# Shorter Pool path for the x2 step in the scan, plus reordered normalisation copies on ScalarE

A Trainium2 kernel in raw Bass, reviewed for correctness before it was run.

## The reference

~~~python
import numpy as np
import jax
import jax.numpy as jnp
def _softmax(x, axis=-1):
    return jax.nn.softmax(x, axis=axis)
def _gelu(x):
    return jax.nn.gelu(x, approximate=True)
def _silu(x):
    return jax.nn.silu(x)
def _sigmoid(x):
    return jax.nn.sigmoid(x)
def _layernorm(x, axis=-1, eps=1e-05):
    m = jnp.mean(x, axis=axis, keepdims=True)
    v = jnp.var(x, axis=axis, keepdims=True)
    return (x - m) / jnp.sqrt(v + eps)
def _scatter_add(tgt, idx, src, axis=0):
    return tgt.at[idx].add(src)
def _segment_sum(src, seg, n):
    return jax.ops.segment_sum(src, seg, n)
kernel_name = 'mk_cond_resid_d4_seqx_r4_6d897b'
def setup_inputs(seed: int=0):
    np.random.seed(seed)
    _w = jnp.asarray
    def _rec_inputs():
        import jax
        import jax.numpy as jnp
        _rk = jax.random.key(seed)
        x = 8.748e-05 + 1 * jax.random.normal(jax.random.fold_in(_rk, 1), (4, 512, 512), jnp.float32)
        _lenS = 512 - jax.random.randint(jax.random.fold_in(_rk, 7), (4,), 0, max(1, 512 // 4) + 1, jnp.int32)
        _lenS2 = 512 - jax.random.randint(jax.random.fold_in(_rk, 8), (4,), 0, max(1, 512 // 4) + 1, jnp.int32)
        fside_BxSx1_0 = -0.00499425 + 1.0058 * jax.random.normal(jax.random.fold_in(_rk, 11), (4, 512, 1), jnp.float32)
        cond_2048 = 0.00513981 + 1.0024 * jax.random.normal(jax.random.fold_in(_rk, 12), (4, 512), jnp.float32)
        return (x, fside_BxSx1_0, cond_2048)
    x, fside_BxSx1_0, cond_2048 = _rec_inputs()
    def _L0_cond_setup():
        import jax, jax.numpy as jnp
        import numpy as np
        G, N, K = (16, 512, 5120)
        key = jax.random.key(seed)
        k1, k2, k3 = jax.random.split(key, 3)
        return {'emb_s': jax.random.normal(k1, (G, N, 1), dtype=jnp.float32), 'emb_t': jax.random.normal(k2, (G, 1, N), dtype=jnp.float32), 'attention_weights': jax.random.normal(k3, (G, N, N), dtype=jnp.float32), 'k': K}
    _L0_cond_all = _L0_cond_setup()
    _L0_cond_in = {k: v for k, v in _L0_cond_all.items() if k in ()}
    del _L0_cond_all
    def _L1_cond_setup():
        import jax, jax.numpy as jnp
        import numpy as np
        HEADS = 16
        EPS = 1e-06
        def _rms_norm(x, g):
            xf = x.astype(jnp.float32)
            y = xf * jax.lax.rsqrt(jnp.mean(xf * xf, axis=-1, keepdims=True) + EPS)
            return y.astype(x.dtype) * g
        key = jax.random.key(seed)
        ks = jax.random.split(key, 6)
        b, n, dim, emb_dim = (4, 512, 512, 512)
        d_head = dim // HEADS
        return {'x': jax.random.normal(ks[0], (b, n, dim), jnp.float32), 'emb': jax.random.normal(ks[1], (b, 1, emb_dim), jnp.float32), 'W_emb': jax.random.normal(ks[2], (emb_dim, 2 * dim), jnp.float32) * emb_dim ** (-0.5), 'b_emb': jnp.zeros((2 * dim,), jnp.float32), 'g_norm': jnp.ones((dim,), jnp.float32), 'W_qkv': jax.random.normal(ks[3], (dim, 3 * dim), jnp.float32) * dim ** (-0.5), 'g_q': jnp.ones((d_head,), jnp.float32), 'g_k': jnp.ones((d_head,), jnp.float32), 'W_out': jax.random.normal(ks[4], (dim, dim), jnp.float32) * dim ** (-0.5)}
    _L1_cond_all = _L1_cond_setup()
    _L1_cond_in = {k: v for k, v in _L1_cond_all.items() if k in ('W_emb', 'b_emb', 'g_norm', 'W_qkv', 'g_q', 'g_k', 'W_out')}
    del _L1_cond_all
    def _L2_cond_setup():
        import jax, jax.numpy as jnp
        import numpy as np
        DT = 0.01
        EPSILON = 0.08
        ALPHA = 0.7
        BETA = 0.8
        CLAMP = 20.0
        B, T, N = (64, 128, 512)
        def _derivative(q, p, drive, coupling, bias):
            i_couple = jnp.tanh(q) @ coupling.T
            dq = q - q ** 3 / 3.0 - p + drive + i_couple + bias
            dp = EPSILON * (q + ALPHA - BETA * p)
            return (dq, dp)
        def _rk4_step(q, p, drive, coupling, bias):
            dq1, dp1 = _derivative(q, p, drive, coupling, bias)
            dq2, dp2 = _derivative(q + 0.5 * DT * dq1, p + 0.5 * DT * dp1, drive, coupling, bias)
            dq3, dp3 = _derivative(q + 0.5 * DT * dq2, p + 0.5 * DT * dp2, drive, coupling, bias)
            dq4, dp4 = _derivative(q + DT * dq3, p + DT * dp3, drive, coupling, bias)
            q_next = q + DT / 6.0 * (dq1 + 2 * dq2 + 2 * dq3 + dq4)
            p_next = p + DT / 6.0 * (dp1 + 2 * dp2 + 2 * dp3 + dp4)
            q_next = jnp.clip(q_next, -CLAMP, CLAMP)
            p_next = jnp.clip(p_next, -CLAMP, CLAMP)
            return (q_next, p_next)
        key = jax.random.key(seed)
        k1, k2, k3, k4 = jax.random.split(key, 4)
        return {'q0': jax.random.normal(k1, (B, N), dtype=jnp.float32), 'p0': jax.random.normal(k2, (B, N), dtype=jnp.float32), 'input_drive_seq': jax.random.normal(k3, (B, T, N), dtype=jnp.float32), 'coupling': jax.random.normal(k4, (N, N), dtype=jnp.float32) * 0.01, 'bias': jnp.zeros((N,), dtype=jnp.float32)}
    _L2_cond_all = _L2_cond_setup()
    _L2_cond_in = {k: v for k, v in _L2_cond_all.items() if k in ('coupling', 'bias')}
    del _L2_cond_all
    def _L3_cond_setup():
        import jax, jax.numpy as jnp
        import numpy as np
        B, T, D = (16, 128, 512)
        key = jax.random.key(seed)
        k0, k1, k2, k3 = jax.random.split(key, 4)
        scale = 1.0 / np.sqrt(D)
        return {'initial_state': jax.random.normal(k0, (B, D), jnp.float32), 'inputs': jax.random.normal(k1, (B, T, D), jnp.float32), 'W_ih': jax.random.normal(k2, (D, 3 * D), jnp.float32) * scale, 'W_hh': jax.random.normal(k3, (D, 3 * D), jnp.float32) * scale, 'b_ih': jnp.zeros((3 * D,), jnp.float32), 'b_hh': jnp.zeros((3 * D,), jnp.float32)}
    _L3_cond_all = _L3_cond_setup()
    _L3_cond_in = {k: v for k, v in _L3_cond_all.items() if k in ('W_ih', 'W_hh', 'b_ih', 'b_hh')}
    del _L3_cond_all
    return {'x': x, 'fside_BxSx1_0': fside_BxSx1_0, 'cond_2048': cond_2048, 'L1_cond_W_emb': _L1_cond_in['W_emb'], 'L1_cond_b_emb': _L1_cond_in['b_emb'], 'L1_cond_g_norm': _L1_cond_in['g_norm'], 'L1_cond_W_qkv': _L1_cond_in['W_qkv'], 'L1_cond_g_q': _L1_cond_in['g_q'], 'L1_cond_g_k': _L1_cond_in['g_k'], 'L1_cond_W_out': _L1_cond_in['W_out'], 'L2_cond_coupling': _L2_cond_in['coupling'], 'L2_cond_bias': _L2_cond_in['bias'], 'L3_cond_W_ih': _L3_cond_in['W_ih'], 'L3_cond_W_hh': _L3_cond_in['W_hh'], 'L3_cond_b_ih': _L3_cond_in['b_ih'], 'L3_cond_b_hh': _L3_cond_in['b_hh']}
def reference(x, fside_BxSx1_0, cond_2048, L1_cond_W_emb, L1_cond_b_emb, L1_cond_g_norm, L1_cond_W_qkv, L1_cond_g_q, L1_cond_g_k, L1_cond_W_out, L2_cond_coupling, L2_cond_bias, L3_cond_W_ih, L3_cond_W_hh, L3_cond_b_ih, L3_cond_b_hh):
    import jax
    import jax.numpy as jnp
    def _L0_cond_ref(emb_s, emb_t, attention_weights, k):
        import jax, jax.numpy as jnp
        import numpy as np
        G, N, K = (16, 512, 5120)
        g, n = (emb_s.shape[0], emb_s.shape[1])
        adj = emb_s * emb_t
        att = jax.nn.softmax(attention_weights, axis=-1) * (1.0 / np.sqrt(n).astype(np.float32))
        adj = adj * att
        diag = jnp.arange(n)
        adj = adj.at[:, diag, diag].set(-jnp.inf)
        flat = adj.reshape(g, n * n)
        _, idx = jax.lax.top_k(flat, k)
        rows = jnp.arange(g)[:, None]
        out = jnp.zeros((g, n * n), dtype=adj.dtype).at[rows, idx].set(1.0)
        return out.reshape(g, n, n)
    def _L1_cond_ref(x, emb, W_emb, b_emb, g_norm, W_qkv, g_q, g_k, W_out):
        import jax, jax.numpy as jnp
        import numpy as np
        HEADS = 16
        EPS = 1e-06
        def _rms_norm(x, g):
            xf = x.astype(jnp.float32)
            y = xf * jax.lax.rsqrt(jnp.mean(xf * xf, axis=-1, keepdims=True) + EPS)
            return y.astype(x.dtype) * g
        b, n, dim = x.shape
        h = HEADS
        d = dim // h
        scale_shift = emb @ W_emb + b_emb
        scale, shift = jnp.split(scale_shift, 2, axis=-1)
        xn = _rms_norm(x, g_norm) * (1.0 + scale) + shift
        qkv = xn @ W_qkv
        qkv = qkv.reshape(b, n, 3, h, d)
        q, k, v = jnp.moveaxis(qkv, 2, 0)
        q = jnp.swapaxes(q, 1, 2)
        k = jnp.swapaxes(k, 1, 2)
        v = jnp.swapaxes(v, 1, 2)
        q = _rms_norm(q, g_q)
        k = _rms_norm(k, g_k)
        logits = jnp.einsum('bhqd,bhkd->bhqk', q, k) * d ** (-0.5)
        attn = jax.nn.softmax(logits, axis=-1)
        o = jnp.einsum('bhqk,bhkd->bhqd', attn, v)
        o = jnp.swapaxes(o, 1, 2).reshape(b, n, dim)
        return o + o @ W_out
    def _L2_cond_ref(q0, p0, input_drive_seq, coupling, bias):
        import jax, jax.numpy as jnp
        import numpy as np
        DT = 0.01
        EPSILON = 0.08
        ALPHA = 0.7
        BETA = 0.8
        CLAMP = 20.0
        B, T, N = (64, 128, 512)
        def _derivative(q, p, drive, coupling, bias):
            i_couple = jnp.tanh(q) @ coupling.T
            dq = q - q ** 3 / 3.0 - p + drive + i_couple + bias
            dp = EPSILON * (q + ALPHA - BETA * p)
            return (dq, dp)
        def _rk4_step(q, p, drive, coupling, bias):
            dq1, dp1 = _derivative(q, p, drive, coupling, bias)
            dq2, dp2 = _derivative(q + 0.5 * DT * dq1, p + 0.5 * DT * dp1, drive, coupling, bias)
            dq3, dp3 = _derivative(q + 0.5 * DT * dq2, p + 0.5 * DT * dp2, drive, coupling, bias)
            dq4, dp4 = _derivative(q + DT * dq3, p + DT * dp3, drive, coupling, bias)
            q_next = q + DT / 6.0 * (dq1 + 2 * dq2 + 2 * dq3 + dq4)
            p_next = p + DT / 6.0 * (dp1 + 2 * dp2 + 2 * dp3 + dp4)
            q_next = jnp.clip(q_next, -CLAMP, CLAMP)
            p_next = jnp.clip(p_next, -CLAMP, CLAMP)
            return (q_next, p_next)
        drive_tbn = jnp.swapaxes(input_drive_seq, 0, 1)
        def scan_fn(carry, drive):
            q, p = carry
            q, p = _rk4_step(q, p, drive, coupling, bias)
            return ((q, p), q)
        (_, _), q_trace_tbn = jax.lax.scan(scan_fn, (q0, p0), drive_tbn)
        return jnp.swapaxes(q_trace_tbn, 0, 1)
    def _L3_cond_ref(initial_state, inputs, W_ih, W_hh, b_ih, b_hh):
        import jax, jax.numpy as jnp
        import numpy as np
        B, T, D = (16, 128, 512)
        def cell(h, x):
            gi = x @ W_ih + b_ih
            gh = h @ W_hh + b_hh
            i_r, i_z, i_n = jnp.split(gi, 3, axis=-1)
            h_r, h_z, h_n = jnp.split(gh, 3, axis=-1)
            r = jax.nn.sigmoid(i_r + h_r)
            z = jax.nn.sigmoid(i_z + h_z)
            n = jnp.tanh(i_n + r * h_n)
            h_new = (1.0 - z) * n + z * h
            return (h_new, h_new)
        xs = jnp.swapaxes(inputs, 0, 1)
        _, hs = jax.lax.scan(cell, initial_state, xs)
        return jnp.swapaxes(hs, 0, 1)
    x = x + _L0_cond_ref(fside_BxSx1_0, cond_2048[:, None, :], x, 5120)
    x = x + _L1_cond_ref(x, cond_2048[:, None, :], L1_cond_W_emb, L1_cond_b_emb, L1_cond_g_norm, L1_cond_W_qkv, L1_cond_g_q, L1_cond_g_k, L1_cond_W_out)
    x = x + _L2_cond_ref(cond_2048, cond_2048, x, L2_cond_coupling, L2_cond_bias)
    x = x + _L3_cond_ref(cond_2048, x, L3_cond_W_ih, L3_cond_W_hh, L3_cond_b_ih, L3_cond_b_hh)
    return x
_drawn_inputs = setup_inputs
def setup_inputs(seed=0):
    import zlib
    import numpy as np
    out = dict(_drawn_inputs(seed))
    spreads = {'L1_cond_b_emb': (0.0, 0.1),
     'L1_cond_g_norm': (1.0, 0.2),
     'L1_cond_g_q': (1.0, 0.6),
     'L1_cond_g_k': (1.0, 0.6),
     'L2_cond_bias': (0.0, 0.1),
     'L3_cond_b_ih': (0.0, 0.687),
     'L3_cond_b_hh': (0.0, 0.8)}
    factors = {}
    for name, (base, spread) in spreads.items():
        noise = np.random.default_rng([zlib.crc32(name.encode()), seed]).standard_normal(out[name].shape)
        drawn = base * np.exp(spread * noise) if base else spread * noise
        out[name] = jnp.asarray(drawn.astype(out[name].dtype))
    for name, factor in factors.items():
        out[name] = (out[name] * factor).astype(out[name].dtype)
    return out
~~~

## The kernel before

This version passed the check below.

Parts that the change does not touch are left out, as marked.

~~~python
from contextlib import ExitStack
import concourse.bass as bass
from concourse import mybir
F32 = mybir.dt.float32
F16 = mybir.dt.float16
BF16 = mybir.dt.bfloat16
I32 = mybir.dt.int32
ALU = mybir.AluOpType
ACT = mybir.ActivationFunctionType
AX_X = mybir.AxisListType.X
P = 128
NB, T, D = 4, 512, 512
KC = D // P
TC = T // P
NT = NB * TC
S16 = KC * NB
HEADS, DH = 16, 32
TOPK = 5120
DIAGONAL = -3.0e38
C_QKV, C_OUT, C_IH, C_HH, C_CPL, C_ALL = 0, 1536, 2048, 3584, 5120, 5632
W_PIECE = C_ALL // 4
DT, EPSILON, ALPHA, BETA, CLAMP = 0.01, 0.08, 0.7, 0.8, 20.0
C_STAGE = [0.5 * DT, 0.5 * DT, DT, DT / 6.0]
W_SCALE = 128.0
GB = 8
NG = T // GB
LAG = 2
GH_CUT = [0, 0, 32, 64, 96]
GI_CUT = [0, 0] + [min(96, 14 * k) for k in range(1, GB)]
CPL_EARLY = 16
PRE = 19
PRE_AT = [0, 5, 9, 13]
def mixed_scan_kernel(nc, x, side, condT, cond, W_emb, b_emb, g_norm, g_qk, W_all, bias_l2, b_gates, out, dbg=None):
    ctx = ExitStack()
    with ctx:
        def sb(name, shape, dt=F32):
            return ctx.enter_context(nc.sbuf_tensor(name, shape, dt))
        def sem(name):
            return ctx.enter_context(nc.semaphore(name))
        bank = [ctx.enter_context(nc.psum_tensor(f"bank{i}", [P, 512], F32)) for i in range(8)]
        R_X = sb("R_X", [P, 8192])
        R_A = sb("R_A", [P, 12288])
        R_B = sb("R_B", [P, 4096])
        R_T = sb("R_T", [P, (T + 1) * S16])
        R_H = sb("R_H", [P, 6144])
        W_Q = sb("W_Q", [P, 2, KC, 1536], F16)
        W_O = sb("W_O", [P, 2, KC, 512], F16)
        X = R_X[:, :].rearrange("p (b t d) -> p b t d", b=NB, t=TC)
        ADJ = R_A[:, 0:8192].rearrange("p (b t d) -> p b t d", b=NB, t=TC)
        ADJ_B = R_A[:, 0:8192].rearrange("p (b n) -> p b n", b=NB)
        TRUNC = R_A[:, 8192:12288].bitcast(BF16).rearrange("p (b n) -> p b n", b=NB)
        MASK = R_B[:, 0:2048].bitcast(F16).rearrange("p (u n) -> p u n", u=2)
        TB = R_B[:, 2048:4096].rearrange("p (b d) -> p b d", b=NB)
        STG = R_T[:, 0:2 * W_PIECE].rearrange("p (u n) -> p u n", u=2)
        HALF = R_T[:, 2 * W_PIECE:4 * W_PIECE].bitcast(F16).rearrange("p (u h n) -> p u h n", u=2, h=2)
        WE = R_H[:, 0:4096].rearrange("p (k n) -> p k n", k=KC)
        X1T = R_T[:, 0:T * 16].rearrange("p (t c b) -> p t c b", t=T, c=KC)
        X1F = R_T[:, 0:(T + 1) * 16].rearrange("p (t s) -> p t s", t=T + 1)
        W_HH = R_X[:, 0:6144].bitcast(F16).rearrange("p (h k n) -> p h k n", h=2, k=KC)
        W_CP = R_X[:, 6144:8192].bitcast(F16).rearrange("p (h k n) -> p h k n", h=2, k=KC)
        W_IH = R_A[:, 0:6144].bitcast(F16).rearrange("p (h k n) -> p h k n", h=2, k=KC)
        W16 = nc.dram_tensor("w16_scratch", (P, 2, KC, C_ALL), F16, kind="Internal").ap()
        W16F = W16.rearrange("p h k n -> p h (k n)")
        XN = R_H[:, 0:2048].bitcast(F16).rearrange("p (h k n) -> p h k n", h=2, k=KC)
        OTH = XN
        OT = R_H[:, 2048:4096].rearrange("p (c n) -> p c n", c=KC)
        XB = OT
        QKH = R_H[:, 4096:5120].bitcast(F16).rearrange("p (u h n) -> p u h n", u=2, h=2)
        xnf = R_H[:, 5120:6144].rearrange("p (u n) -> p u n", u=2)
        XH = R_B[:, 0:2048].rearrange("p (t d) -> p t d", t=TC)
        PT = R_B[:, :].rearrange("p (u k n) -> p u k n", u=2, k=KC)
        QS = R_A[:, 0:4096].bitcast(F16).rearrange("p (h n) -> p h n", h=HEADS)
        KS = R_A[:, 4096:8192].bitcast(F16).rearrange("p (h n) -> p h n", h=HEADS)
        V = R_A[:, 8192:12288].rearrange("p (t h e) -> p t h e", t=TC, h=HEADS)
        X1V = R_T[:, 0:T * S16].rearrange("p (t c b) -> p c b t", t=T, c=KC)
        sqf = sb("sqf", [P, 2, 512])
        sd = sb("sd", [P, 2, 512])
        qn = sb("qn", [P, 2, 512])
        ri = sd[:, 0, :]
        identf = sb("identf", [P, P])
        blk32 = sb("blk32", [P, P])
        ident16 = sb("ident16", [P, P], F16)
        ones16 = sb("ones16", [P, P], F16)
        M16 = sb("M16", [P, TC, 32], F16)
        sideT = sb("sideT", [P, NT])
        bemb = sb("bemb", [P, 8])
        gn = sb("gn", [P, KC])
        gqk = sb("gqk", [P, 2])
        gqs = sb("gqs", [P, 2])
        mod_a = sb("mod_a", [P, KC, NB])
        mod_b = sb("mod_b", [P, KC, NB])
        nmx = sb("nmx", [P, NT])
        esum = sb("esum", [P, NT])
        rsum = sb("rsum", [P, NT])
        rsc = sb("rsc", [P, NT])
        bitf = sb("bitf", [P, 32])
        biti = sb("biti", [P, 32], I32)
        key = sb("key", [P, NB], I32)
# ... lines 99 to 169 left out
        s_ol = sem("attention_lo")
        s_y = sem("out_projected")
        s_ye = sem("out_projection_read")
        s_x1 = sem("x1_ready")
        cT = sb("cT", [P, S16])
        bl2 = sb("bl2", [P, S16])
        bg24 = sb("bg24", [P, 24])
        BIASB = sb("BIASB", [P, 12, GB * NB])
        ones = sb("ones", [P, GB * NB])
        TT = sb("TT", [P, KC, 2, NB], F16)
        HH = sb("HH", [P, KC, 2, NB], F16)
        tf = sb("tf", [P, S16])
        sq = sb("sq", [P, S16])
        zc = sb("zc", [P, 32])
        dd = sb("dd", [P, 2, 32])
        dd6 = sb("dd6", [P, 2, 32])
        wa = sb("wa", [P, 32])
        wb = sb("wb", [P, 32])
        w4 = sb("w4", [P, 32])
        e1 = sb("e1", [P, 32])
        e2 = sb("e2", [P, 32])
        e3 = sb("e3", [P, 32])
        gq = sb("gq", [P, S16])
        gp = sb("gp", [P, S16])
        ncub = sb("ncub", [P, S16])
        base = sb("base", [P, S16])
        part = sb("part", [P, S16])
        XGn = sb("XGn", [P, KC, 2, GB, NB], F16)
        XGc = sb("XGc", [P, KC, 2, GB, NB], F16)
        gie = sb("gie", [P, 4, GB * NB])
        GIn = sd[:, 1, 0:384].rearrange("p (n c) -> p n c", n=12)
# ... lines 201 to 213 left out
        Z = sb("Z", [P, 128])
        QP = bank[0][:, 0:S16]
# ... lines 216 to 218 left out
        CPL = bank[1][:, 0:32].rearrange("p (h j b) -> p h j b", h=2, j=KC)
        GHN = bank[2][:, 0:64].rearrange("p (h n b) -> p h n b", h=2, n=8)
        GHZ = bank[5][:, 0:32].rearrange("p (h n b) -> p h n b", h=2, n=4)
        GI = [bank[i][:, 0:256].rearrange("p (n h c) -> p n h c", n=4, h=2) for i in (3, 4, 6)]
        def v4(a):
            return a.rearrange("p (c b) -> p c b", b=NB)
        s_prep = sem("scan_params_ready")
        s_wl = sem("scan_weights_loaded")
        s_q = sem("q_ready")
        s_qs = sem("q_stored")
        s_t1 = sem("tanh_hi_ready")
        s_tf = sem("tanh_ready")
        s_sq = sem("square_ready")
        s_t2 = sem("tanh_lo_ready")
        s_cp = sem("couple_ready")
        s_pre = sem("vec_pre")
        s_clip = sem("state_clipped")
        s_dd = sem("drive_ready")
        s_dsum = sem("drive_summed")
        s_x2 = sem("x2_ready")
        s_xh = sem("x2_hi_ready")
        s_xl = sem("x2_lo_ready")
        s_xg = sem("x2_group_ready")
        s_gim = sem("gi_matmuls_done")
        s_gie = sem("gi_half_summed")
        s_gin = sem("gi_next_ready")
        s_gic = sem("gi_current_ready")
        s_ghnr = sem("gh_nr_done")
        s_ghz = sem("gh_z_done")
        s_ones = sem("ones_ready")
        s_nr1 = sem("nr_half")
        s_nr = sem("nr_ready")
        s_r = sem("r_ready")
        s_rn = sem("rn_ready")
        s_np = sem("n_pre_ready")
        s_n = sem("n_ready")
# ... lines 255 to 264 left out
        GH_MM = [(half, k, wblk + j, slot + j)
                 for slot, wblk in ((0, 8), (4, 0), (8, 4)) for half in (1, 0) for j in range(4) for k in range(KC)]
        GI_MM = [(half, k, wblk + j) for wblk in (0, 4, 8) for j in range(4) for half in (1, 0) for k in range(KC)]
# ... lines 268 to 274 left out
        SPLIT_MM = [(hw, hx, c) for hw, hx in ((0, 0), (0, 1), (1, 0)) for c in range(KC)]
        ST_BANK = [2, 3, 4]
        PIECES = 4 * KC
        block = ctx.enter_context(nc.Block())
        @block.tensor
        def _(pe):
            def scan_group(g, rk, gi, gru, tail):
                for k in range(GB):
                    n = g * GB + k
                    m = n - LAG * GB
                    for s in range(4):
# ... lines 286 to 302 left out
                        if gi and s == 0 and k:
                            if k == 1:
                                pe.wait_ge(s_xg, g)
                                if tail or gru:
                                    pe.wait_ge(s_gin, g * 3 - 3)
# ... lines 308 to 340 left out
                    mm = pe.matmul(bank[4][:, n * NB:(n + 1) * NB], WE[:, c, n * P:(n + 1) * P],
                                   cT[:, c * NB:(c + 1) * NB], start=(c == 0), stop=(c == KC - 1))
            mm.then_inc(s_emb, 1)
            def count(e, pair, after_unread=False):
                for j in range(2):
                    pe.wait_ge(s_mask, e * 2 + (j + 1))
                    if j == 0 and after_unread:
                        pe.wait_ge(s_c16, e)
                    for t in range(16):
                        mm = pe.matmul(bank[pair][:, j:j + 1], MASK[:, j, t * P:(t + 1) * P], ones16[:, 0:1],
                                       start=(t == 0), stop=(t == 15))
                    mm.then_inc(s_mused, 1)
                mm2 = None
                pe.wait_ge(s_mused, e * 2 + 2)
                pe.wait_ge(s_c16, e + 1)
                pe.matmul(bank[2 + pair][:, 0:2], ones16[:, :], c16[:, 2 * pair:2 * pair + 2],
                          start=True, stop=True).then_inc(s_tot, 1)
            pe.wait_ge(s_const, 1)
            count(0, 0)
            count(1, 1)
            count(2, 0)
            count(3, 1)
            count(4, 0)
            with pe.Fori(0, 14) as i:
                count(i * 2 + 5, 1)
                count(i * 2 + 6, 0)
            count(33, 0, True)
            with pe.Fori(0, 16) as i:
                count(i * 2 + 34, 1)
                count(i * 2 + 35, 0)
            pe.wait_ge(s_wq, 32)
            pe.wait_ge(s_kv, 2)
            with pe.Fori(0, NB) as b:
                pe.wait_ge(s_xb, b * 4 + 4)
                pe.wait_ge(s_ye, b * 4 + 4)
                for c in range(KC):
# ... lines 377 to 380 left out
                    mm.then_inc(s_raw, 1)
                pe.wait_ge(s_xhat, b * 4 + 4)
                for c in range(KC):
                    if c >= 2:
# ... lines 385 to 490 left out
        def _(act):
            def truncate(i):
                b, t = i // TC, i % TC
                act.wait_ge(s_diag, i + 1)
                act.activation(TRUNC[:, b, t * D:(t + 1) * D],
                               ADJ[:, b, t, :].bitcast(BF16).rearrange("p (n e) -> p e n", e=2)[:, 1, :],
                               ACT.Copy).then_inc(s_trunc, 1)
            def scan_group(g, rk, gi, gru, tail):
                for k in range(GB):
                    n = g * GB + k
                    m = n - LAG * GB
                    after = tail or (gru and k > 0)
                    for s in range(4):
                        if rk:
                            act.wait_ge(s_q, n * 4 + (s + 1))
                            act.activation(TT[:, :, 0, :], v4(QP), ACT.Tanh).then_inc(s_t1, 1)
                            act.activation(tf[:, :], QP, ACT.Tanh).then_inc(s_tf, 1)
                            if s == 0:
                                act.wait_ge(s_clip, n + 1)
                            act.activation(sq[:, :], zc[:, 0:16] if s == 0 else QP, ACT.Square,
                                           scale=(C_STAGE[s] / 3.0) ** 0.5).then_inc(s_sq, 1)
                        if gru and k == 0 and s == 1:
                            act.wait_ge(s_gin, g * 3 - 3)
                            if tail:
                                act.wait_ge(s_zg, m)
                            act.activation(GIc[:, 4:16, :], GIn[:, :, :], ACT.Copy).then_inc(s_gic, 1)
                        if after and s == 0:
                            act.wait_ge(s_np, m)
# ... lines 519 to 521 left out
                        if after and s == 1:
                            act.wait_ge(s_h, m + 1)
                            act.activation(HH[:, :, 0, :], v4(hst[:, :]), ACT.Copy).then_inc(s_h1, 1)
                        if gru and s == 3:
                            act.wait_ge(s_nr, m + 1)
# ... lines 527 to 534 left out
            for i in range(NT - 6, NT):
                truncate(i)
            def copy_counts(e, pair):
                act.wait_ge(s_mused, e * 2 + 2)
                act.activation(c16[:, 2 * pair:2 * pair + 2], bank[pair][:, 0:2], ACT.Copy).then_inc(s_c16, 1)
            def weight_hi(i, u, first=False):
                act.wait_ge(s_wld[u], i * 16 + 16)
                if not first:
                    act.wait_ge(s_wst[u], i * 16)
                act.activation(HALF[:, u, 0, :], STG[:, u, :], ACT.Copy, scale=W_SCALE).then_inc(s_whi, 1)
            for e in range(2):
                copy_counts(e, e % 2)
# ... lines 547 to 555 left out
                copy_counts(i * 4 + 8, 0)
                weight_hi(i + 1, 1)
            copy_counts(33, 0)
            with act.Fori(0, 16) as i:
                copy_counts(i * 2 + 34, 1)
                copy_counts(i * 2 + 35, 0)
            act.wait_ge(s_x0, NT)
            act.wait_ge(s_ye, 4)
            with act.Fori(0, NB) as b:
                for t in range(TC):
                    act.activation((sqf, sd)[t // 2][:, t % 2, :], X[:, b, t, :], ACT.Square,
                                   accum_out=ssx[:, t:t + 1]).then_inc(s_ss, 1)
                act.wait_ge(s_ss, b * 4 + 4)
                act.activation(stdx[:, :], ssx[:, :], ACT.Sqrt, bias=eps[:, 0:1], scale=1.0 / D).then_inc(s_std, 1)
                act.wait_ge(s_rstd, b + 1)
                for t in range(TC):
                    act.activation(XH[:, t, :], X[:, b, t, :], ACT.Copy, scale=rstd[:, t:t + 1]).then_inc(s_xhat, 1)
                for c in range(KC):
                    act.wait_ge(s_raw, b * 4 + (c + 1))
                    act.activation(X1V[:, c, b, :], bank[c % 2][:, :], ACT.Copy).then_inc(s_rawE, 1)
                for c in range(KC):
                    act.wait_ge(s_xnf, b * 4 + (c + 1))
                    act.activation(XN[:, 0, c, :], xnf[:, c % 2, :], ACT.Copy).then_inc(s_xnh, 1)
                for cc in range(10):
                    if cc < 8:
                        act.wait_ge(s_qk, b * 8 + (cc + 1))
                        if cc >= 2:
                            act.wait_ge(s_ssq, b * 8 + (cc - 1))
                        act.activation(sqf[:, cc % 2, :], bank[4 + cc % 2][:, :], ACT.Square,
                                       scale=1.0 / W_SCALE).then_inc(s_sqf, 1)
                    if 1 <= cc <= 8:
                        act.wait_ge(s_ssq, b * 8 + cc)
                        if cc >= 3:
                            act.wait_ge(s_qn, b * 8 + (cc - 2))
                        act.activation(sd[:, (cc - 1) % 2, :], bank[6 + (cc - 1) % 2][:, :], ACT.Sqrt,
                                       bias=eps[:, 0:1], scale=1.0 / DH).then_inc(s_sd, 1)
                    if cc >= 2:
                        act.wait_ge(s_qn, b * 8 + (cc - 1))
                        if cc >= 4:
                            act.wait_ge(s_qks[cc - 4], b * 192 + 192)
                        act.activation(QKH[:, cc % 2, 0, :], qn[:, cc % 2, :], ACT.Copy).then_inc(s_qh, 1)
                for t in range(TC):
                    act.wait_ge(s_v, b * 4 + (t + 1))
                    act.activation(V[:, t, :, 0:DH], bank[4 + t % 2][:, :].rearrange("p (h d) -> p h d", h=HEADS),
                                   ACT.Copy, scale=1.0 / W_SCALE).then_inc(s_ve, 1)
                def attention_hi(c):
                    act.wait_ge(s_ao, b * 16 + (4 * c + 4))
                    act.activation(OTH[:, 0, c, :], OT[:, c, :], ACT.Copy).then_inc(s_oh, 1)
                for h in range(HEADS):
                    act.wait_ge(s_mt, b * 16 + (h + 1))
                    act.activation(QS[96:128, h, :], bank[5][96:128, :].bitcast(F16)[:, 0:512], ACT.Copy).then_inc(s_mc, 1)
                    for t in range(TC):
                        act.wait_ge(s_st, b * 64 + (4 * h + t + 1))
                        if t == 0 and h >= 2:
                            act.wait_ge(s_av, b * 16 + (h - 1))
                        act.activation(PT[:, h % 2, t, :], bank[ST_BANK[(4 * h + t) % 3]][:, :], ACT.Exp,
                                       scale=float(DH) ** -0.5).then_inc(s_e, 1)
                    if h % 4 == 1 and h > 1:
                        attention_hi(h // 4 - 1)
                attention_hi(3)
            act.wait_ge(s_prep, 1)
            act.activation(HH[:, :, 0, :], v4(cT[:, :]), ACT.Copy).then_inc(s_h1, 1)
            groups(act, scan_group)
            act.wait_ge(s_np, T)
# ... lines 620 to 623 left out
        def _(v):
            def evacuate_gi(g, gate, first):
# ... lines 626 to 629 left out
                v.scalar_tensor_tensor(out=gie[:, :, :], in0=src[:, :, 1, :], scalar=1.0 / W_SCALE,
                                       in1=BIASB[:, 4 * gate:4 * gate + 4, :], op0=ALU.mult, op1=ALU.add).then_inc(s_gie, 1)
                v.wait_ge(s_gie, g * 3 - 2 + gate)
                v.scalar_tensor_tensor(out=GIn[:, 4 * gate:4 * gate + 4, :], in0=src[:, :, 0, :], scalar=1.0 / W_SCALE,
                                       in1=gie[:, :, :], op0=ALU.mult, op1=ALU.add).then_inc(s_gin, 1)
            def tanh_low(count):
                v.wait_ge(s_t1, count)
                v.wait_ge(s_tf, count)
                v.tensor_tensor(TT[:, :, 1, :], v4(tf[:, :]), TT[:, :, 0, :], ALU.subtract).then_inc(s_t2, 1)
            def gru_n(m, t):
                v.wait_ge(s_rn, m + 1)
                v.tensor_tensor(v4(npre[:, :]), v4(rn[:, :]), GIc[:, 12:16, t * NB:(t + 1) * NB],
                                ALU.add).then_inc(s_np, 1)
            def scores(b):
                four = slice(b * TC, (b + 1) * TC)
# ... lines 645 to 661 left out
            def gru_z_half(m, t):
                v.wait_ge(s_ghz, m + 1)
                v.scalar_tensor_tensor(out=v4(zg1[:, :]), in0=GHZ[:, 1], scalar=1.0 / W_SCALE,
                                       in1=GIc[:, 8:12, t * NB:(t + 1) * NB], op0=ALU.mult, op1=ALU.add).then_inc(s_zg1, 1)
            def gru_z(m):
                v.wait_ge(s_zg1, m + 1)
                v.scalar_tensor_tensor(out=v4(zg[:, :]), in0=GHZ[:, 0], scalar=1.0 / W_SCALE,
                                       in1=v4(zg1[:, :]), op0=ALU.mult, op1=ALU.add).then_inc(s_zg, 1)
            def scan_group(g, rk, gi, gru, tail):
                for k in range(GB):
                    n = g * GB + k
# ... lines 673 to 680 left out
                    for s in range(4):
# ... lines 682 to 685 left out
                        if (rk or (k == 0 and gi)) and s == 0:
                            if static and n == 0:
                                v.tensor_copy(zc[:, :], zz[0]).then_inc(s_clip, 1)
                            else:
                                v.wait_ge(s_qs, n * 4)
                                if not (static and n < 2):
                                    v.wait_ge(s_x2, n - 1)
                                v.tensor_scalar(zc[:, :], zz[0], -CLAMP, CLAMP, ALU.max, ALU.min).then_inc(s_clip, 1)
                        if rk and s == 0:
                            tanh_low(n * 4 + 1)
                            v.wait_ge(s_clip, n + 1)
                            v.wait_ge(s_dd, n + 1)
                            v.scalar_tensor_tensor(out=wa[:, :], in0=dd[:, k % 2, :], scalar=0.5 * DT, in1=zc[:, :],
                                                   op0=ALU.mult, op1=ALU.add)
# ... lines 700 to 796 left out
            for pair in range(2):
# ... lines 798 to 802 left out
                v.scalar_tensor_tensor(out=cand[:, two], in0=key[:, two], scalar=biti[:, 0:1], in1=neg[:, two],
                                       op0=ALU.bitwise_or, op1=ALU.bitwise_xor).then_inc(s_cand, 1)
            def decide_bit(e, pair, d, bit):
                two = slice(2 * pair, 2 * pair + 2)
                v.wait_ge(s_tot, e + 1)
# ... lines 808 to 812 left out
                v.scalar_tensor_tensor(out=cand[:, two], in0=key[:, two], scalar=biti[:, bass.ds(bit + 1, 1)],
                                       in1=neg[:, two], op0=ALU.bitwise_or, op1=ALU.bitwise_xor).then_inc(s_cand, 1)
            def compare_next(e, pair, d, source):
                for j in range(2):
                    v.wait_ge(s_cand, d + 1)
                    v.wait_ge(s_mused, e * 2 + (j - 1))
                    v.tensor_scalar(MASK[:, j, :], source[:, 2 * pair + j, :], candf[:, 2 * pair + j:2 * pair + j + 1],
                                    None, ALU.is_ge).then_inc(s_mask, 1)
            def weight_lo(i, u):
                v.wait_ge(s_whi, i * 2 + (u + 1))
                v.scalar_tensor_tensor(out=HALF[:, u, 1, :], in0=STG[:, u, :], scalar=W_SCALE, in1=HALF[:, u, 0, :],
                                       op0=ALU.mult, op1=ALU.subtract).then_inc(s_wlo, 1)
            v.wait_ge(s_trunc, NT)
            compare_next(2, 0, 2, TRUNC)
# ... lines 827 to 846 left out
            for b in range(NB):
                for t in range(TC):
                    v.scalar_tensor_tensor(out=X[:, b, t, :], in0=ADJ[:, b, t, :], scalar=candf[:, b:b + 1],
                                           in1=X[:, b, t, :], op0=ALU.is_ge, op1=ALU.add).then_inc(s_x0, 1)
            v.wait_ge(s_x0, NT)
            v.memset(eps[:, :], 1e-6).then_inc(s_ye, 4)
            with v.Fori(0, NB) as b:
                for t in range(TC):
                    v.tensor_copy(XB[:, t, :], X[:, b, t, :]).then_inc(s_xb, 1)
                v.wait_ge(s_std, b + 1)
                v.reciprocal(rstd[:, :], stdx[:, :]).then_inc(s_rstd, 1)
                for c in range(KC + 1):
                    if c < KC:
# ... lines 860 to 862 left out
                        v.tensor_scalar(xnf[:, c % 2, :], bank[2 + c % 2][:, :], mod_a[:, c, bass.ds(b, 1)],
                                        mod_b[:, c, bass.ds(b, 1)], ALU.mult, ALU.add).then_inc(s_xnf, 1)
                    if c:
                        v.wait_ge(s_xnh, b * 4 + c)
                        v.tensor_tensor(XN[:, 1, c - 1, :], xnf[:, (c - 1) % 2, :], XN[:, 0, c - 1, :],
                                        ALU.subtract).then_inc(s_xn, 1)
                for cc in range(9):
                    if cc < 8:
                        v.wait_ge(s_sd, b * 8 + (cc + 1))
                        v.reciprocal(sd[:, cc % 2, :], sd[:, cc % 2, :]).then_inc(s_rr, 1)
                    if cc:
# ... lines 874 to 876 left out
                        v.tensor_tensor(QKH[:, (cc - 1) % 2, 1, :], qn[:, (cc - 1) % 2, :], QKH[:, (cc - 1) % 2, 0, :],
                                        ALU.subtract).then_inc(s_ql, 1)
                    if cc < 8:
                        v.wait_ge(s_rr, b * 8 + (cc + 1))
# ... lines 881 to 902 left out
                for c in range(KC):
                    v.wait_ge(s_oh, b * 4 + (c + 1))
                    v.tensor_tensor(OTH[:, 1, c, :], OT[:, c, :], OTH[:, 0, c, :], ALU.subtract).then_inc(s_ol, 1)
                for n in range(KC + 1):
                    if n < KC:
# ... lines 908 to 910 left out
                        v.scalar_tensor_tensor(out=qn[:, n % 2, :], in0=bank[n % 2][:, :], scalar=1.0 / W_SCALE,
                                               in1=OT[:, n, :], op0=ALU.mult, op1=ALU.add).then_inc(s_ye, 1)
                    if n:
                        v.wait_ge(s_ye, b * 4 + (4 + n))
                        v.tensor_tensor(X1V[:, n - 1, b, :], X1V[:, n - 1, b, :], qn[:, (n - 1) % 2, :],
                                        ALU.add).then_inc(s_x1, 1)
            v.memset(ones[:, :], 1.0).then_inc(s_ones, 1)
            v.wait_ge(s_ones, 1)
            for i in range(12):
                v.tensor_scalar(BIASB[:, i, :], ones[:, :], bg24[:, i:i + 1], bg24[:, 12 + i:13 + i] if i < 8 else None,
                                ALU.mult, ALU.add if i < 8 else ALU.bypass)
            for i in range(4):
                v.tensor_scalar(GIc[:, i, :], ones[:, :], bg24[:, 20 + i:21 + i], None, ALU.mult)
            for u in range(2):
                v.memset(dd[:, u, 16:32], EPSILON * ALPHA)
            v.memset(X1F[:, T], 0.0)
            v.tensor_copy(zz[0][:, 0:16], cT[:, :])
            v.tensor_copy(zz[0][:, 16:32], cT[:, :])
            v.tensor_copy(hst[:, :], cT[:, :]).then_inc(s_prep, 1)
            v.wait_ge(s_prep, 1)
            v.tensor_copy(QP, cT[:, :]).then_inc(s_q, 1)
            groups(v, scan_group)
            gru_n(T - 1, GB - 1)
            gru_z_half(T - 1, GB - 1)
            gru_z(T - 1)
        @block.gpsimd
        def _(pool):
            def update_h(m):
                pool.wait_ge(s_n, m + 1)
                pool.tensor_tensor(hd[:, :], hst[:, :], ng[:, :], ALU.subtract).then_inc(s_hd, 1)
                pool.wait_ge(s_z, m + 1)
                pool.wait_ge(s_hd, m + 1)
                pool.tensor_tensor(zd[:, :], zs[:, :], hd[:, :], ALU.mult).then_inc(s_zd, 1)
                pool.wait_ge(s_zd, m + 1)
                pool.tensor_tensor(hst[:, :], ng[:, :], zd[:, :], ALU.add).then_inc(s_h, 1)
            def add_h(m):
                pool.wait_ge(s_h, m + 2)
                pool.tensor_tensor(X1F[:, m], X1F[:, m], hst[:, :], ALU.add).then_inc(s_o, 1)
            def drive(n, u):
                pool.tensor_tensor(dd[:, u, 0:16], X1F[:, n], bl2[:, :], ALU.add).then_inc(s_dsum, 1)
                pool.wait_ge(s_dsum, n + 1)
                pool.tensor_scalar(dd6[:, u, :], dd[:, u, :], DT / 6.0, 1.0, ALU.mult, ALU.mult).then_inc(s_dd, 1)
            def scan_group(g, rk, gi, gru, tail):
                for k in range(GB):
                    n = g * GB + k
                    m = n - LAG * GB
                    after = tail or (gru and k > 0)
                    static = isinstance(n, int)
                    if after:
                        update_h(m - 1)
                        pool.wait_ge(s_h1, m + 1)
                        pool.tensor_tensor(HH[:, :, 1, :], v4(hst[:, :]), HH[:, :, 0, :], ALU.subtract).then_inc(s_h2, 1)
                    ends = k == 0 and not rk and gi
                    if rk or ends:
                        pool.wait_ge(s_clip, n + 1)
                    if rk and not (static and n == 0 and False):
                        last = None
                        drive(n + 1, (k + 1) % 2)
                    if (rk or ends) and not (static and n == 0):
                        t = (k - 1) % GB
                        pool.tensor_tensor(X1F[:, n - 1], X1F[:, n - 1], zc[:, 0:16], ALU.add).then_inc(s_x2, 1)
                        pool.wait_ge(s_x2, n)
                        pool.tensor_copy(XGn[:, :, 0, t, :], v4(X1F[:, n - 1])).then_inc(s_xh, 1)
                        pool.wait_ge(s_xh, n)
                        pool.tensor_tensor(XGn[:, :, 1, t, :], v4(X1F[:, n - 1]), XGn[:, :, 0, t, :],
                                           ALU.subtract).then_inc(s_xl, 1)
                        if k == 0:
                            pool.wait_ge(s_xl, n)
                            if not (static and g == 1):
                                pool.wait_ge(s_gim, g * 3 - 3)
                            pool.tensor_copy(XGc[:, :, :, :, :], XGn[:, :, :, :, :]).then_inc(s_xg, 1)
                    if after:
                        add_h(m - 1)
            for a in (identf, blk32):
                pool.memset(a[:, :], 0.0 if a is identf else 1.0)
            pool.memset(ones16[:, :], 1.0)
            pool.memset(M16[:, :, :], 0.0)
            for j in range(31):
                pool.memset(bitf[:, j:j + 1], float(2 ** (30 - j)))
            pool.memset(bitf[:, 31:32], 0.0).then_inc(s_bits, 1)
            pool.wait_ge(s_bits, 1)
            pool.affine_select(out=identf[:, :], in_=identf[:, :], compare_op=ALU.not_equal, fill=1.0, base=0,
                               pattern=[[-1, P]], channel_multiplier=1).then_inc(s_iota, 1)
            pool.affine_select(out=blk32[:, :], in_=blk32[:, :], compare_op=ALU.is_ge, fill=0.0, base=0,
                               pattern=[[-32, 4], [0, 32]], channel_multiplier=1).then_inc(s_iota, 1)
            pool.wait_ge(s_iota, 2)
# ... lines 997 to 1001 left out
                pool.wait_ge(s_adj, i + 1)
                a = ADJ[:, b, t, t * P:(t + 1) * P]
                pool.affine_select(out=a, in_=a, compare_op=ALU.not_equal, fill=DIAGONAL, base=0,
                                   pattern=[[-1, P]], channel_multiplier=1).then_inc(s_diag, 1)
            pool.wait_ge(s_x0, NT)
            pool.memset(KS[96:128, :, :], -1.0).then_inc(s_kv, 1)
            pool.wait_ge(s_kv, 1)
            pool.memset(V[:, :, :, DH:2 * DH], 1.0).then_inc(s_kv, 1)
            pool.wait_ge(s_prep, 1)
            pool.wait_ge(s_x1, 16)
            if dbg is not None:
                pool.wait_ge(s_we, 32)
            pool.wait_ge(s_h1, 1)
            pool.tensor_tensor(HH[:, :, 1, :], v4(hst[:, :]), HH[:, :, 0, :], ALU.subtract).then_inc(s_h2, 1)
            pool.tensor_copy(hd[:, :], hst[:, :]).then_inc(s_h, 1)
            drive(0, 0)
            groups(pool, scan_group)
            update_h(T - 1)
            add_h(T - 1)
        @block.sync
        def _(sp):
            for b in range(NB):
                sp.dma_start(X[:, b], x[b].rearrange("(t p) d -> p t d", p=P)).then_inc(sx[b], 16)
                if b == 0:
                    sp.dma_start(sideT[:, :], side).then_inc(s_par, 16)
                    sp.dma_start(cT[:, :], condT).then_inc(s_par, 16)
                    sp.dma_start(bemb[:, :], b_emb).then_inc(s_par, 16)
                    sp.dma_start(gn[:, :], g_norm).then_inc(s_par, 16)
                    sp.dma_start(gqk[:, :], g_qk).then_inc(s_par, 16)
                    sp.dma_start(bl2[:, :], bias_l2).then_inc(s_par, 16)
                    sp.dma_start(bg24[:, :], b_gates).then_inc(s_par, 16)
# ... lines 1033 to 1051 left out
            with sp.Fori(0, NB) as b:
                for cc in range(8):
                    stack = (QS, KS)[cc % 2]
                    for half in range(2):
                        sp.wait_ge((s_qh, s_ql)[half], b * 8 + (cc + 1))
                        for r in ((0, 2), (1,))[half] if cc % 2 == 0 else ((0, 1), (2,))[half]:
                            for g in range(4):
                                sp.dma_start(stack[32 * r:32 * r + 32, 4 * (cc // 2) + g, :],
                                             QKH[32 * g:32 * g + 32, cc % 2, half, :]).then_inc(s_qks[cc], 16)
            sp.wait_ge(s_xhat, NT)
            sp.wait_ge(s_xb, NT)
            sp.dma_start(W_CP, W16[:, :, :, C_CPL:C_ALL]).then_inc(s_wl, 16)
# ... lines 1064 to 1066 left out
            if dbg is not None:
                sp.wait_ge(s_x1, 16)
                sp.dma_start(dbg, X1F[:, 0:T]).then_inc(s_we, 16)
                sp.wait_ge(s_we, 32)
            with sp.Fori(0, NG) as j:
                sp.wait_ge(s_o, j * GB + GB)
                sp.dma_start(out[:, bass.ds(j * GB, GB), :], X1F[:, bass.ds(j * GB, GB), :]).then_inc(s_out, 16)
            sp.wait_ge(s_out, 16 * NG)
_ORDER = ["x", "side", "condT", "cond", "W_emb", "b_emb", "g_norm", "g_qk", "W_all", "bias_l2", "b_gates"]
def kernel(x, fside_BxSx1_0, cond_2048, L1_cond_W_emb, L1_cond_b_emb, L1_cond_g_norm, L1_cond_W_qkv, L1_cond_g_q,
# ... lines 1077 to 1086 left out
    arrays = {
# ... lines 1088 to 1094 left out
        "g_qk": np.stack([np.tile(np.asarray(L1_cond_g_q), P // DH), np.tile(np.asarray(L1_cond_g_k), P // DH)], axis=1),
# ... lines 1096 to 1101 left out
    args = [nc.dram_tensor(f"in_{k}", arrays[k].shape, mybir.dt.from_np(arrays[k].dtype), kind="ExternalInput").ap()
            for k in _ORDER]
    out = nc.dram_tensor("out_x", (P, T, S16), F32, kind="ExternalOutput").ap()
# ... lines 1105 to 1109 left out
~~~

## The change

The change shortens the GpSimd work that follows each clipped state. The x2 sum goes to a small buffer, `x2f`, while the fp16 high part is formed directly from `X1F` and `zc`. The drive is split into a sum and a scale so that the scale covers the latency of the x2 operations, and the in-place update of `X1F` moves off the critical chain. The slow single-source Pool operations become `tensor_tensor` with constant tiles (`dt6`, `ones16`). On ScalarE, the first raw transpose is evacuated before the four `XH` copies, so TensorE gets its bank back sooner.

~~~diff
--- before.py
+++ after.py
@@ -79,9 +79,9 @@
         ri = sd[:, 0, :]
         identf = sb("identf", [P, P])
         blk32 = sb("blk32", [P, P])
         ident16 = sb("ident16", [P, P], F16)
-        ones16 = sb("ones16", [P, P], F16)
+        ones16 = sb("ones16", [P, 2 * KC * GB * NB], F16)
         M16 = sb("M16", [P, TC, 32], F16)
         sideT = sb("sideT", [P, NT])
         bemb = sb("bemb", [P, 8])
         gn = sb("gn", [P, KC])
@@ -181,8 +181,10 @@
         tf = sb("tf", [P, S16])
         sq = sb("sq", [P, S16])
         zc = sb("zc", [P, 32])
         dd = sb("dd", [P, 2, 32])
+        dt6 = sb("dt6", [P, 32])
+        x2f = sb("x2f", [P, S16])
         dd6 = sb("dd6", [P, 2, 32])
         wa = sb("wa", [P, 32])
         wb = sb("wb", [P, 32])
         w4 = sb("w4", [P, 32])
@@ -235,8 +237,9 @@
         s_clip = sem("state_clipped")
         s_dd = sem("drive_ready")
         s_dsum = sem("drive_summed")
         s_x2 = sem("x2_ready")
+        s_xf = sem("x2_full_ready")
         s_xh = sem("x2_hi_ready")
         s_xl = sem("x2_lo_ready")
         s_xg = sem("x2_group_ready")
         s_gim = sem("gi_matmuls_done")
@@ -352,9 +355,9 @@
                     mm.then_inc(s_mused, 1)
                 mm2 = None
                 pe.wait_ge(s_mused, e * 2 + 2)
                 pe.wait_ge(s_c16, e + 1)
-                pe.matmul(bank[2 + pair][:, 0:2], ones16[:, :], c16[:, 2 * pair:2 * pair + 2],
+                pe.matmul(bank[2 + pair][:, 0:2], ones16[:, 0:P], c16[:, 2 * pair:2 * pair + 2],
                           start=True, stop=True).then_inc(s_tot, 1)
             pe.wait_ge(s_const, 1)
             count(0, 0)
             count(1, 1)
@@ -567,13 +570,14 @@
                                    accum_out=ssx[:, t:t + 1]).then_inc(s_ss, 1)
                 act.wait_ge(s_ss, b * 4 + 4)
                 act.activation(stdx[:, :], ssx[:, :], ACT.Sqrt, bias=eps[:, 0:1], scale=1.0 / D).then_inc(s_std, 1)
                 act.wait_ge(s_rstd, b + 1)
-                for t in range(TC):
-                    act.activation(XH[:, t, :], X[:, b, t, :], ACT.Copy, scale=rstd[:, t:t + 1]).then_inc(s_xhat, 1)
                 for c in range(KC):
                     act.wait_ge(s_raw, b * 4 + (c + 1))
                     act.activation(X1V[:, c, b, :], bank[c % 2][:, :], ACT.Copy).then_inc(s_rawE, 1)
+                    if c == 0:
+                        for t in range(TC):
+                            act.activation(XH[:, t, :], X[:, b, t, :], ACT.Copy, scale=rstd[:, t:t + 1]).then_inc(s_xhat, 1)
                 for c in range(KC):
                     act.wait_ge(s_xnf, b * 4 + (c + 1))
                     act.activation(XN[:, 0, c, :], xnf[:, c % 2, :], ACT.Copy).then_inc(s_xnh, 1)
                 for cc in range(10):
@@ -922,8 +926,9 @@
             for i in range(4):
                 v.tensor_scalar(GIc[:, i, :], ones[:, :], bg24[:, 20 + i:21 + i], None, ALU.mult)
             for u in range(2):
                 v.memset(dd[:, u, 16:32], EPSILON * ALPHA)
+            v.memset(dt6[:, :], DT / 6.0)
             v.memset(X1F[:, T], 0.0)
             v.tensor_copy(zz[0][:, 0:16], cT[:, :])
             v.tensor_copy(zz[0][:, 16:32], cT[:, :])
             v.tensor_copy(hst[:, :], cT[:, :]).then_inc(s_prep, 1)
@@ -945,12 +950,13 @@
                 pool.tensor_tensor(hst[:, :], ng[:, :], zd[:, :], ALU.add).then_inc(s_h, 1)
             def add_h(m):
                 pool.wait_ge(s_h, m + 2)
                 pool.tensor_tensor(X1F[:, m], X1F[:, m], hst[:, :], ALU.add).then_inc(s_o, 1)
-            def drive(n, u):
+            def sum_drive(n, u):
                 pool.tensor_tensor(dd[:, u, 0:16], X1F[:, n], bl2[:, :], ALU.add).then_inc(s_dsum, 1)
+            def scale_drive(n, u):
                 pool.wait_ge(s_dsum, n + 1)
-                pool.tensor_scalar(dd6[:, u, :], dd[:, u, :], DT / 6.0, 1.0, ALU.mult, ALU.mult).then_inc(s_dd, 1)
+                pool.tensor_tensor(dd6[:, u, :], dd[:, u, :], dt6[:, :], ALU.mult).then_inc(s_dd, 1)
             def scan_group(g, rk, gi, gru, tail):
                 for k in range(GB):
                     n = g * GB + k
                     m = n - LAG * GB
@@ -959,27 +965,33 @@
                     if after:
                         update_h(m - 1)
                         pool.wait_ge(s_h1, m + 1)
                         pool.tensor_tensor(HH[:, :, 1, :], v4(hst[:, :]), HH[:, :, 0, :], ALU.subtract).then_inc(s_h2, 1)
-                    ends = k == 0 and not rk and gi
-                    if rk or ends:
+                    x2 = (rk or (k == 0 and gi)) and not (static and n == 0)
+                    t = (k - 1) % GB
+                    if rk or x2:
                         pool.wait_ge(s_clip, n + 1)
-                    if rk and not (static and n == 0 and False):
-                        last = None
-                        drive(n + 1, (k + 1) % 2)
-                    if (rk or ends) and not (static and n == 0):
-                        t = (k - 1) % GB
+                    if rk:
+                        sum_drive(n + 1, (k + 1) % 2)
+                    if x2:
+                        pool.tensor_tensor(x2f[:, :], X1F[:, n - 1], zc[:, 0:16], ALU.add).then_inc(s_xf, 1)
+                        pool.tensor_tensor(XGn[:, :, 0, t, :], v4(X1F[:, n - 1]), v4(zc[:, 0:16]),
+                                           ALU.add).then_inc(s_xh, 1)
+                    if rk:
+                        scale_drive(n + 1, (k + 1) % 2)
+                    if x2:
+                        pool.wait_ge(s_xf, n)
+                        pool.wait_ge(s_xh, n)
+                        pool.tensor_tensor(XGn[:, :, 1, t, :], v4(x2f[:, :]), XGn[:, :, 0, t, :],
+                                           ALU.subtract).then_inc(s_xl, 1)
                         pool.tensor_tensor(X1F[:, n - 1], X1F[:, n - 1], zc[:, 0:16], ALU.add).then_inc(s_x2, 1)
-                        pool.wait_ge(s_x2, n)
-                        pool.tensor_copy(XGn[:, :, 0, t, :], v4(X1F[:, n - 1])).then_inc(s_xh, 1)
-                        pool.wait_ge(s_xh, n)
-                        pool.tensor_tensor(XGn[:, :, 1, t, :], v4(X1F[:, n - 1]), XGn[:, :, 0, t, :],
-                                           ALU.subtract).then_inc(s_xl, 1)
                         if k == 0:
                             pool.wait_ge(s_xl, n)
                             if not (static and g == 1):
                                 pool.wait_ge(s_gim, g * 3 - 3)
-                            pool.tensor_copy(XGc[:, :, :, :, :], XGn[:, :, :, :, :]).then_inc(s_xg, 1)
+                            pool.tensor_tensor(XGc[:, :, :, :, :].rearrange("p c h t b -> p (c h t b)"),
+                                               XGn[:, :, :, :, :].rearrange("p c h t b -> p (c h t b)"), ones16[:, :],
+                                               ALU.mult).then_inc(s_xg, 1)
                     if after:
                         add_h(m - 1)
             for a in (identf, blk32):
                 pool.memset(a[:, :], 0.0 if a is identf else 1.0)
@@ -1013,9 +1025,10 @@
                 pool.wait_ge(s_we, 32)
             pool.wait_ge(s_h1, 1)
             pool.tensor_tensor(HH[:, :, 1, :], v4(hst[:, :]), HH[:, :, 0, :], ALU.subtract).then_inc(s_h2, 1)
             pool.tensor_copy(hd[:, :], hst[:, :]).then_inc(s_h, 1)
-            drive(0, 0)
+            sum_drive(0, 0)
+            scale_drive(0, 0)
             groups(pool, scan_group)
             update_h(T - 1)
             add_h(T - 1)
         @block.sync
~~~

## The check

The check is the build for the chip, then a run in the instruction-level simulator with its race detector on. The run must end, and the outputs must be finite and agree with the reference within bounds. The ways it can end:

A. it passes
B. a data race: two accesses to the same memory (SBUF, PSUM or DRAM) that nothing orders, a PSUM bank conflict among them
C. a semaphore race: a wait that different increments can meet, or an increment or clear that is not ordered with a wait and can change what the wait sees
D. deadlock or hang: instructions wait on each other for ever, whether the build finds the cycle, the simulator stops, or the run times out
E. NaN or inf turns up in an output or on the way
F. wrong values: finite, but they differ from the reference by more than the check allows
G. a read of memory that was never written or still holds another tile's data, or an access out of bounds
H. the build refuses the kernel: no space, an operand or instruction that the hardware rules do not allow, or a check of the builder such as low-precision accumulation
I. the chip stops the program with an error

## The review, before the run

**ScalarE reorder.** ACT now waits for `s_raw` at b*4+1 before the `XH` copies. PE issues raw chunks 0 and 1 before it needs any evacuation, and it waits for `s_xhat` only after all four raw chunks. No cycle forms. `s_xhat` still rises by 4 per trip and reaches 16 before `W_CP` is loaded over X. `XH` (R_B) and `X1V` (R_T) do not overlap, and the `s_rstd` wait still precedes both.

**Constants.** `dt6` is set by VectorE before the copy that raises `s_prep`, and Pool waits for `s_prep`. `dd[:, u, 16:32]` already relies on the same pattern. `ones16` is filled by `pool.memset(ones16[:, :], 1.0)`, which covers all 256 columns. The visible matmul that needs 128 columns now takes `ones16[:, 0:P]`.

**Space.** Growth is 256 + 128 + 64 = 448 bytes per partition. The large regions take about 200,768 bytes of roughly 208 KiB usable (the Trainium skill, "SBUF — State Buffer"). The visible small tensors take most of the remainder, so a refusal is possible but not shown.

**Counts.**
- `sum_drive(0)` and `scale_drive(0)` give 1 each. At step n both reach n+2, which matches `pool.wait_ge(s_dsum, n + 1)` called with n+1.
- `s_xf`, `s_xh`, `s_xl` and `s_x2` each reach n at step n, for n = 1..512.
- Pool gains no wait on another engine, so there is no deadlock.

**`zc`.** VectorE rewrites it after `v.wait_ge(s_x2, n - 1)`. The `s_x2` operation is now the last Pool reader of `zc`, so this is safe.

**`x2f`.** The low-part read at n precedes the `s_x2` increment n. VectorE waits for that increment before clip n+1, and Pool waits for `s_clip` n+2 before the next write. This reuse is ordered.

**`X1F`.** The in-place update comes after the waits on `s_xf` and `s_xh`, which cover both readers. `add_h` reads the row 16 steps later, ordered through `s_x2` and `s_clip`. The last row is ordered through `s_xg` and the GRU chain.

**Numerics.** High is fp16(x1+q), low is x2f − high, and the copy multiplies by 1. The values match the old ones. The shapes are [P,4,4] and [P,256] throughout.

**`XGn`, the least trusted place.** At k == 0 the `XGc` operation reads all of `XGn` and raises `s_xg`. At k == 1 the high part overwrites `XGn[:, :, 0, 0, :]`.

In the old code Pool first waited for `s_dsum`, then for `s_x2` at n. Both were raised by Pool operations issued after the `XGc` copy, so the copy had finished before `XGn` was written. The new code issues `sum_drive`, `x2f` and the high part with no such wait. The `s_dsum` wait now sits in `scale_drive`, after the write.

From group 2 on, k == 1 has `after` true, and `update_h` waits for its own `s_hd`, which restores the order.

Group 1 has no GRU. At n = 9 the only wait between read and write is `s_clip` >= 10. VectorE's clip 9 needs `s_x2` >= 8, and that operation is issued before the `XGc` operation. PE waits for `s_xg` only in its own step 9. No semaphore chain therefore runs from the `XGc` read at n = 8 to the `XGn` write at n = 9; only Pool program order does.

Each Pool core serves its own partitions in order, so the data would probably survive on silicon. The Trainium skill, "GPSIMD Engine Reference", says completion does not hold back the next Pool instruction.

Whether the detector accepts program order for a write after a read is the open question. The surrounding code orders same-engine reuse by semaphore everywhere visible. It even spreads the unused Square outputs over four buffers, `(sqf, sd)[t // 2][:, t % 2, :]`. That suggests the detector does not accept program order.

Chances: A 0.41, B 0.45, C 0.02, D 0.02, E 0.01, F 0.02, G 0.01, H 0.05, I 0.01.

Forecast: B

## The result

The version failed with a data race.

~~~text
RaceCondition: Single-core race (core 0)
WRITE(XGn) without proper synchronization with prior op READ(XGn) which is Pool instruction #118, but this WRITE is only synchronized with Pool instructions through #117.
Prior Instruction I-16031 :  PL TensorTensor wait:S[x2_lo_ready]>=8 out=[dt.float16@XGc_set:[[256, 128], [1, 256]]] in=[dt.float16@XGn_set:[[256, 128], [1, 256]], dt.float16@ones16_set:[[256, 128], [1, 256]]] op=AluOpType.mult  update:S[x2_group_ready]++1
Current Instruction I-16035 :  PL TensorTensor out=[dt.float16@XGn_set:[[256, 128], [64, 4], [1, 4]]] in=[dt.float32@R_T_set+128:[[8208, 128], [1, 16]], dt.float32@zc_set:[[32, 128], [1, 16]]] op=AluOpType.add  update:S[x2_hi_ready]++1
~~~

## The repair

A later version passed the same check. Against the failing version:

~~~diff
--- before.py
+++ after.py
@@ -967,18 +967,22 @@
                         pool.wait_ge(s_h1, m + 1)
                         pool.tensor_tensor(HH[:, :, 1, :], v4(hst[:, :]), HH[:, :, 0, :], ALU.subtract).then_inc(s_h2, 1)
                     x2 = (rk or (k == 0 and gi)) and not (static and n == 0)
                     t = (k - 1) % GB
                     if rk or x2:
                         pool.wait_ge(s_clip, n + 1)
                     if rk:
                         sum_drive(n + 1, (k + 1) % 2)
                     if x2:
+                        if not (static and n == 1):
+                            pool.wait_ge(s_xl, n - 1)
+                        if k == 1 and not (static and g == 0):
+                            pool.wait_ge(s_xg, g)
                         pool.tensor_tensor(x2f[:, :], X1F[:, n - 1], zc[:, 0:16], ALU.add).then_inc(s_xf, 1)
                         pool.tensor_tensor(XGn[:, :, 0, t, :], v4(X1F[:, n - 1]), v4(zc[:, 0:16]),
                                            ALU.add).then_inc(s_xh, 1)
                     if rk:
                         scale_drive(n + 1, (k + 1) % 2)
                     if x2:
                         pool.wait_ge(s_xf, n)
                         pool.wait_ge(s_xh, n)
                         pool.tensor_tensor(XGn[:, :, 1, t, :], v4(x2f[:, :]), XGn[:, :, 0, t, :],
~~~

## Why

**The fault.** It is a write-after-read on `XGn` between two Pool instructions with no wait between them that covers the completion of the first. The reader is the group copy at k == 0, the new `pool.tensor_tensor(XGc[...]...)` that raises `s_xg`. The writer is the high part at k == 1, `pool.tensor_tensor(XGn[:, :, 0, t, :], v4(X1F[:, n - 1]), v4(zc[:, 0:16]), ALU.add)`.

**Which trip.** The prior instruction waits for `x2_lo_ready` >= 8, so it belongs to n = 8, which is g = 1, k = 0. The current instruction reads `R_T_set+128`. Rows of `X1F` are 16 elements, so this is row 8, and n - 1 = 8 gives n = 9, k = 1. Then t = (1 - 1) % 8 = 0, and the write covers columns that the copy reads.

**Why the order is lost.** In code order on Pool at n = 8 come the low part, the `s_x2` addition and the `XGc` copy. At n = 9 Pool waits for `s_clip` >= 10. VectorE raises that value after `v.wait_ge(s_x2, n - 1)`, which is `s_x2` >= 8. The eighth increment comes from the addition just before the copy. The chain therefore reaches Pool's instruction before the copy and stops there. This matches "only synchronized with Pool instructions through #117", with the read being #118.

`sum_drive(10, ...)` and the `x2f` addition follow the copy, but nothing waits on them before the write. Group 1 has no GRU, so `update_h`, with its wait on `s_hd`, does not run there.

**What used to order it.** In the old code, at step n, `drive` was called with n + 1 and waited for `s_dsum` at n + 2, and then `pool.wait_ge(s_x2, n)` preceded the write to `XGn`. Both increments came from Pool instructions issued after the copy. The change moved the `s_dsum` wait into `scale_drive`, after the write, moved the `s_x2` addition behind the low part, and dropped Pool's wait on it.

**The repair.** The line that removes the fault is `pool.wait_ge(s_xg, g)`, under `if k == 1 and not (static and g == 0)`. `s_xg` rises once per group, at k == 0, from group 1 on. At group g the value g is reached only when that group's copy has completed. This is a real completion wait on the reader, so it cures the order instead of hiding it.

`pool.wait_ge(s_xl, n - 1)` does not cover this pair. At n = 9 it asks for 8, and that increment comes from the low part, which is issued before the copy. It orders the reuse of `x2f`, which the chain through `s_x2` and `s_clip` already appears to order. The repair with only one of the two waits was not run.

The repaired version keeps the ScalarE reorder, `dt6`, the wider `ones16` and the multiply form of the copy, and it passes. None of them has a part in the failure.

**What is not settled.** The printed message holds one report. By the code, groups from 2 on are ordered at k == 1 through `update_h`, but nothing printed shows the detector's view of them in the failing version.

## On a chip

Probably only the checker objects. By the Trainium skill's GPSIMD Engine Reference, core k serves the same 16 partitions of every instruction and starts the next one after its own share, and both instructions here cover all 128 partitions, so each core would read its part of `XGn` before overwriting it. The page's measured hazard concerns partitions that a different core wrote, and nothing shown tests this pair on a chip.

## The review in hindsight

The forecast was right, and so was the place. The deciding step was following `s_clip` >= 10 at n = 9 back to `s_x2` >= 8, and seeing that this increment is issued before the `XGc` operation. The tool reported that boundary as #117 against #118.

The review also found the two old waits that had done the ordering, and saw that group 1 lacks `update_h` while the groups from 2 on run it at k == 1.

One piece of support was weak. To judge whether the detector accepts program order, the review cited the Square outputs spread over `(sqf, sd)[t // 2][:, t % 2, :]`. Those are write-after-write pairs on ScalarE, so they say little about a write after a read on Pool.

## What to carry to other kernels

When waits are moved later or operations are reordered on one engine, list what each old wait ordered besides the value it was written for. Here waits on `s_dsum` and `s_x2` also kept the next write of `XGn` behind the group copy. This race detector does not take Pool's program order as order for a write after a read, so trace a semaphore chain that starts at the completion of the reader itself or, as in the old code here, of a later Pool compute instruction. Check the trips where optional phases are absent, because a wait in such a phase may be the only cover elsewhere.
